# A change to a kernel

A Trainium2 kernel in Tile. Each change is traced through the code before it is run; then its result is given, and at the end why.

## The inputs

From the reference program:

~~~python
kernel_name = 'mk_gnn_preln_d1_gnn_r8_1a4c0d'
_drawn_inputs = setup_inputs
def setup_inputs(seed: int=0):
    np.random.seed(seed)
    _w = jnp.asarray
    def _rec_inputs():
        import jax
        import jax.numpy as jnp
        _gk = jax.random.key(seed)
        x = -0.0005121 + 1.001 * jax.random.normal(jax.random.fold_in(_gk, 1), (6250, 64), jnp.float32)
        _s = jax.random.randint(jax.random.fold_in(_gk, 2), (100000,), 0, 6250, jnp.int32)
        _d = jax.random.randint(jax.random.fold_in(_gk, 3), (100000,), 0, 6250, jnp.int32)
        _loop = jnp.arange(6250, dtype=jnp.int32)
        src = jnp.concatenate([_s, _d, _loop])
        dst = jnp.concatenate([_d, _s, _loop])
        _o = jnp.argsort(dst, stable=True)
        src = src[_o]
        dst = dst[_o]
        edge_attr_64 = -8.16379e-05 + 0.999858 * jax.random.normal(jax.random.fold_in(_gk, 12), (206250, 64), jnp.float32)
        return (x, src, dst, edge_attr_64)
    x, src, dst, edge_attr_64 = _rec_inputs()
    def _L0_gnn_setup():
        import jax, jax.numpy as jnp
        import numpy as np
        N_NODES = 6250
        N_EDGES = 200000
        HID = 64
        key = jax.random.key(seed)
        ks = jax.random.split(key, 8)
        node_feat = jax.random.normal(ks[0], (N_NODES, HID), dtype=jnp.float32)
        edge_feat = jax.random.normal(ks[1], (N_EDGES, HID), dtype=jnp.float32)
        src = jax.random.randint(ks[2], (N_EDGES,), 0, N_NODES, dtype=jnp.int32)
        dst = jax.random.randint(ks[3], (N_EDGES,), 0, N_NODES, dtype=jnp.int32)
        s1 = 1.0 / np.sqrt(HID)
        s2 = 1.0 / np.sqrt(2 * HID)
        W1 = jax.random.uniform(ks[4], (HID, 2 * HID), jnp.float32, -s1, s1)
        b1 = jax.random.uniform(ks[5], (2 * HID,), jnp.float32, -s1, s1)
        W2 = jax.random.uniform(ks[6], (2 * HID, HID), jnp.float32, -s2, s2)
        b2 = jax.random.uniform(ks[7], (HID,), jnp.float32, -s2, s2)
        return {'node_feat': node_feat, 'edge_feat': edge_feat, 'src': src, 'dst': dst, 'W1': W1, 'b1': b1, 'W2': W2, 'b2': b2}
    _L0_gnn_all = _L0_gnn_setup()
    _L0_gnn_in = {k: v for k, v in _L0_gnn_all.items() if k in ('W1', 'b1', 'W2', 'b2')}
    del _L0_gnn_all
    return {'x': x, 'src': src, 'dst': dst, 'edge_attr_64': edge_attr_64, 'L0_gnn_W1': _L0_gnn_in['W1'], 'L0_gnn_b1': _L0_gnn_in['b1'], 'L0_gnn_W2': _L0_gnn_in['W2'], 'L0_gnn_b2': _L0_gnn_in['b2']}
def setup_inputs(seed=0):
    import zlib
    import numpy as np
    out = dict(_drawn_inputs(seed))
    spreads = {}
    factors = {'L0_gnn_b1': 7.07, 'L0_gnn_b2': 3.761}
    for name, (base, spread) in spreads.items():
        noise = np.random.default_rng([zlib.crc32(name.encode()), seed]).standard_normal(out[name].shape)
        drawn = base * np.exp(spread * noise) if base else spread * noise
        out[name] = jnp.asarray(drawn.astype(out[name].dtype))
    for name, factor in factors.items():
        out[name] = (out[name] * factor).astype(out[name].dtype)
    return out
~~~

## The kernel

This version passes the check below. Parts that the changes do not touch are left out, as marked.

~~~python
import math
from contextlib import ExitStack
import concourse.bass as bass
import concourse.tile as tile
from concourse import mybir
from concourse.bass import ds
from concourse.masks import make_identity
from concourse._compat import with_exitstack
F32 = mybir.dt.float32
BF16 = mybir.dt.bfloat16
I32 = mybir.dt.int32
I16 = mybir.dt.int16
# ... lines 13 to 16 left out
OP = mybir.AluOpType
AX = mybir.AxisListType
PSUM = bass.MemoryType.PSUM
P = 128
N = 6250
E = 206250
D = 64
# ... lines 24 to 26 left out
J = 8
G = -(-E // (P * J))
GN = 256
GB = 2
W = 42
CN = 42
# ... lines 33 to 40 left out
assert WQ <= QP and JQ * QP == 128 and QS[-1] + WQ == CN
WR = 64
WR_BITS = 6
ACOLS = N + W + WR
GP = 24
GA = G - GP
EA = GA * P * J
JL = 4
assert (E - (G - 1) * P * J) <= P * JL and J % JL == 0
HI = 49
LO_BITS = 7
DST_BITS = 13
V = 3
SLOTS = 128
K = V * HI
NX = 14
BT = 84
BN = V * BT
NW = 22
SB = 3
ST = 6
# ... lines 62 to 68 stand in the diff
TILES = NW * BT + LAST
NWIN = TILES - NX
NS = NWIN * V
IC = -(-NWIN // P)
PC = -(-IC // 2)
FAR = 16383
NC = NS // CN
CV = CN // V
assert NC * CN == NS and BN % CN == 0 and CV * V == CN and NX == CV
RC = P // JQ
NT = -(-NC // RC)
L1 = 256
NR = GN * P * J // L1 // P
QA = 96
assert QA > GA // 2
DUMP = N + 2
A8 = 8
WS = 4
WL = 5
WE = 6
ONE = 0x38
MARK = 0x4300
EB = 36
HT = 18
# ... lines 93 to 99 stand in the diff
NEED_P = N - 31 * GP - 6
OPENING_US = 8.0
@with_exitstack
def gnn_kernel(ctx: ExitStack, tc: tile.TileContext, x, src_t, dst_t, dst_g, edge, w1, b1, w2, b2, out):
    nc = tc.nc
    start = [b * BN - (NX * V if b > SB else 0) for b in range(NW + 1)] + [NS]
    while start[-1] < N:
        start.append(min(start[-1] + BN, N))
    NB = len(start) - 1
    pairs = [(start[b + 1] - start[b]) // 2 for b in range(NB)]
    assert max(pairs) == NP and 2 * sum(pairs) == N and start[NW] + MORE == NS
    def nodes(b):
        return start[b + 1] - start[b] + (MORE if b == NW - 1 else 0)
    def columns_of_block(b):
        return BN + (MORE if b == NW - 1 else 0)
    def block_of(n):
        b = min(n // STEPS, NW - 1)
        return b, n - b * STEPS
    consts = ctx.enter_context(tc.tile_pool(name="consts", bufs=1))
    dram = ctx.enter_context(tc.tile_pool(name="dram", bufs=1, space=bass.MemoryType.DRAM))
    ps = ctx.enter_context(tc.tile_pool(name="ps", bufs=2, space=PSUM))
    work = ctx.enter_context(tc.tile_pool(name="work", bufs=2))
    small = ctx.enter_context(tc.tile_pool(name="small", bufs=1))
    table = dram.tile([HI * P, D], F32, name="table")
    packed = dram.tile([QA * 2 * P * J, 1], I32, name="packed")
    agg = consts.tile([P, ACOLS], F32, name="sums")
    h2 = consts.tile([P, HI, 2 * D], F32R, name="h2")
    kq = consts.tile([P, 2, R, 2, 2], BF16, name="kq")
    kv = consts.tile([P, R, 2, 2], BF16, name="kv")
    late = ctx.enter_context(tc.tile_pool(name="late", bufs=1))
# ... lines 130 to 134 left out
    nc.sync.dma_start(firsts_i.unsqueeze(2), dst_g.rearrange("q h (r k) -> q (h r) k", k=L1)[:, :, 0:1])
    src = pr.tile([P, (GA + GA % 2) * J], I32, name="src")
    nc.scalar.dma_start(src, src_t[:, :(GA + GA % 2) * J])
    dstn = pr.tile([P, 2, P * J], I32, name="dstn")
    nc.sync.dma_start(dstn, dst_g)
    firstp_i = small.tile([1, GP + GA % 2], I32, name="firstp_i")
    nc.scalar.dma_start(firstp_i.rearrange("o (q h k) -> o q h k", h=2, k=1),
                        dst_g[GA // 2:G // 2, :, 0:1].unsqueeze(0))
    xl = consts.tile([P, HI, D], F32, tag="x", name="xl")
# ... lines 144 to 156 left out
    ln_one = small.tile([P, 1], F32, name="ln_one")
    nc.vector.memset(ln_one, math.log(ONE) - P * math.log(256.0))
# ... lines 159 to 162 left out
    nc.gpsimd.iota(iota_hw, pattern=[[HW, IC + 1]], base=0, channel_multiplier=0,
                   allow_small_or_imprecise_dtypes=True)
    iota_v = pr.tile([P, P], F32, name="iota_v")
    nc.gpsimd.iota(iota_v, pattern=[[V, P]], base=-HW, channel_multiplier=0,
                   allow_small_or_imprecise_dtypes=True)
    nfirst = small.tile([P, IC], F32, name="nfirst")
    nc.gpsimd.iota(nfirst, pattern=[[HW, IC]], base=0, channel_multiplier=V,
# ... lines 170 to 174 left out
    iota = consts.tile([P, WR], F32, name="iota")
    nc.gpsimd.iota(iota, pattern=[[1, WR]], base=0, channel_multiplier=0,
                   allow_small_or_imprecise_dtypes=True)
    iota_a = consts.tile([P, A8], BF16, name="iota_a")
    nc.gpsimd.iota(iota_a, pattern=[[4, A8]], base=P, channel_multiplier=0,
                   allow_small_or_imprecise_dtypes=True)
    iota_w = consts.tile([P, WE], BF16, name="iota_w")
    nc.gpsimd.iota(iota_w, pattern=[[1, WE]], base=P, channel_multiplier=0,
                   allow_small_or_imprecise_dtypes=True)
    edge_w = small.tile([P, 4], F32, name="edge_w")
    for k, of in enumerate((1.0 - W, 0.5, WQ - 0.5)):
        nc.gpsimd.memset(edge_w[:, k:k + 1], of)
    needed = small.tile([1, GP], F32, name="needed")
    nc.gpsimd.iota(needed, pattern=[[31, GP]], base=NEED_P, channel_multiplier=0,
                   allow_small_or_imprecise_dtypes=True)
    begins_i = pr.tile([P, NC], I32, name="begins_i")
    nc.gpsimd.iota(begins_i, pattern=[[CV, NC]], base=P, channel_multiplier=-1)
    row_e = small.tile([1, JQ], F32, name="row_e")
    nc.gpsimd.iota(row_e, pattern=[[CQ, JQ]], base=0, channel_multiplier=0, allow_small_or_imprecise_dtypes=True)
    row_n = small.tile([1, RC, JQ], F32, name="row_n")
    for q in range(JQ):
        nc.gpsimd.iota(row_n[:, :, q], pattern=[[CN, RC]], base=QS[q], channel_multiplier=0,
                       allow_small_or_imprecise_dtypes=True)
    iota_q = small.tile([P, CQ], I16, name="iota_q")
    nc.gpsimd.iota(iota_q, pattern=[[CN, CQ]], base=CN - 1, channel_multiplier=0)
# ... lines 200 to 229 left out
    pf = ps.tile([P, IC], F32, tag="po", name="pf", bufs=1)
# ... lines 231 to 241 left out
    def gather(rows, source, index, op=OP.bypass):
# ... lines 243 to 247 left out
    def fetch_row(i):
        at = rows_at + i * L1 if i < 11 else squares_at + (i - 11) * L1
        rows_of[i] = agg[:, at:at + L1].bitcast(I32)
        gather(rows_of[i], dst_g.rearrange("q h (r k) -> (q h r) k", k=L1), row_i[:, i:i + 1])
    def seek(i0, n):
        for i in range(i0, i0 + n):
            nc.scalar.activation(agg[:, junk_at:junk_at + L1 // 2].bitcast(BF16), rows_of[i], AF.Sign,
                                 bias=nhalf[:, i:i + 1], accum_out=first[:, i, 1:2])
    def place(i0, n):
        to = first[:, i0:i0 + n, 0]
# ... lines 258 to 262 left out
    rel_p = dst_p.bitcast(F32)
# ... lines 264 to 267 left out
    cols = small.tile([P, NT + 1], F32, name="cols")
    cols_i = small.tile([P, NT], I32, name="cols_i")
    known = {}
    def chunk_starts(c0, c1, tag="po", bufs=1):
# ... lines 272 to 295 left out
        for t, of in rows:
            nc.tensor.matmul(px[:, t:t + 1], of.rearrange("o c q -> o (c q)"), ones[0:1, 0:1], start=True, stop=True)
        known["t", t0] = px
    def chunk_index(t0, t1):
        px = known.pop(("t", t0))
        nc.vector.tensor_copy(cols_i[:, t0:t1], px[:, t0:t1])
        nc.vector.tensor_scalar(cols[:, t0:t1], px[:, t0:t1], -float(CN), float(CN * EA), op0=OP.mult, op1=OP.add)
        if t0 == 0:
            nc.vector.tensor_copy(cols[:, NT:], px[:, NT:])
    pvs = {}
    dsts = {}
    def fetch_dst(t):
        dsts[t] = late.tile([P, CQ], I32, tag="dstq", bufs=2, name="dstq")
        gather(dsts[t], dst_g.rearrange("q h (k o) -> (q h k) o", o=1), cols_i[:, t:t + 1])
    def chunk_nodes(t):
        dst = dsts.pop(t)
        relq = dst.bitcast(F32)
        nc.vector.tensor_scalar(relq, dst, cols[:, NT:], float(CN * RC * t), op0=OP.subtract, op1=OP.subtract)
        nc.vector.scalar_tensor_tensor(relq, iota_q, cols[:, t:t + 1], relq, op0=OP.subtract, op1=OP.max)
        known["n", t] = relq
    def chunk_turn(t):
        relq = known.pop(("n", t)).rearrange("r (p k) -> r k p", k=JP)
        pt = ps.tile([P, JP, P], F32, tag="po", name="pdst", bufs=1)
        for k in range(JP):
            nc.tensor.transpose(pt[:, k, :], relq[:, k, :], ident)
        nc.scalar.activation(rel[:, t * RC:(t + 1) * RC].rearrange("p c q k -> p (c q) k"),
                             pt.rearrange("p k r -> p r k"), AF.Copy)
    feats = {}
    bases = {}
    bank = ps.tile([P, 512], F32, name="bank", bufs=1)
    nc.vector.memset(bank, 0.0)
    units = []
    for b in range(NW):
        c0 = start[b] // CN
        c1 = c0 + nodes(b) // CN
        units += [(b, c, min(c1 - c, GB), i) for i, c in enumerate(range(c0, c1, GB))]
    assert sum(unit[2] for unit in units) == NC
    of_block = [[u for u, unit in enumerate(units) if unit[0] == b] for b in range(NW)]
    first_edges = {}
    def load_chunk(u, k):
# ... lines 336 to 338 left out
        if k == 0:
            first_edges[u] = nc.values_load_multi_w_load_instructions(
                starts_i[0:1, c:c + n], engines=[mybir.EngineType.SP], min_val=0, max_val=G * P * J - CE,
                skip_runtime_bounds_check_because="sums of edges before, at most that by a min")[1]
            feats[u] = {}
        if k < n:
            feats[u][k] = work.tile([P, CT, D], F32, name="feat", bufs=4)
            nc.sync.dma_start(feats[u][k].rearrange("p (q k) d -> p q (k d)", q=JQ),
                              edge[ds(first_edges[u][k], CE), :].rearrange("(q p k) d -> p q (k d)", p=P, k=JP))
    def load(u):
        for k in range(GB):
# ... lines 350 to 352 left out
    def chunk_hot(u):
        _, c, n, _ = units[u]
        hot_of[u] = work.tile([P, GB, CT, WQ], F32, tag="hotf", name="hotf")
        nc.vector.tensor_tensor(hot_of[u][:, :n].rearrange("p c j w -> p (c j) w"),
                                rel[:, c:c + n].rearrange("p c q k -> p (c q k)").unsqueeze(2)
                                .to_broadcast([P, n * CT, WQ]),
                                iota[:, :WQ].unsqueeze(1).to_broadcast([P, n * CT, WQ]), op=OP.is_equal)
    def chunk_sum(u, c):
        _, _, n, i = units[u]
        at = (i * GB + c) * D
        for k in range(JP):
            for q in range(JQ):
                j = q * JP + k
                nc.tensor.matmul(bank[q * QP:q * QP + WQ, at:at + D], hot_of[u][:, c, j, :], feats[u][c][:, j, :],
                                 start=(k == 0), stop=(k == JP - 1))
        for k in range(c, c + 1 if c < n - 1 else GB):
            load_chunk(u + 2, k)
    def take_sums(b):
        n = sum(units[u][2] for u in of_block[b]) * D
        by_node[b] = spare["by_node"]
        nc.scalar.activation(by_node[b][:, :n], bank[:, :n], AF.Copy)
# ... lines 374 to 379 left out
    def ring_from(b):
        return min(c for _, _, c in ring_runs(b, 0, columns_of_block(b)))
    def at_columns(b, a, z):
        return [(u, v, c - ring_from(b)) for u, v, c in ring_runs(b, a, z)]
    def chunk_place(u):
        b, c, n, i = units[u]
        for k in range(n):
            o = (c + k) * CN - start[b]
            at = (i * GB + k) * D
            for a, z, to in at_columns(b, o, o + CN):
                nc.tensor.matmul(pvs[b][k * D:(k + 1) * D, to:to + z - a], by_node[b][:, at:at + D],
                                 select[:, a - o:z - o], start=False, stop=False)
    def tiles_of(g):
        return J if g < G - 1 else JL
    to_add = []
# ... lines 395 to 419 stand in the diff
            base_i[0:1, g - GA:g - GA + n], engines=[mybir.EngineType.DVE], min_val=0, max_val=N - 1,
            skip_runtime_bounds_check_because="clamped to 0 .. N - 1 where base_i is written")[1]
        bases.update({g + i: got[i] for i in range(n)})
    xh = xl
    stat = agg[:, stat_at:stat_at + 4 * HI].rearrange("p (k h) -> p k h", k=4)
    mean, var, rs, t = (stat[:, k, :] for k in range(4))
    thirds = [(0, 16), (16, 32), (32, HI)]
    squares = {}
    def wide(a, h0, h1):
        return a[:, h0:h1].unsqueeze(2).to_broadcast([P, h1 - h0, D])
    def norm_mean():
        nc.vector.tensor_reduce(mean, xh, AX.X, OP.add)
        nc.vector.tensor_scalar(mean, mean, 1.0 / D, None, op0=OP.mult)
    def norm_center(k):
        h0, h1 = thirds[k]
        nc.vector.tensor_tensor(xh[:, h0:h1], xh[:, h0:h1], wide(mean, h0, h1), op=OP.subtract)
        part = agg[:, squares_at + h0 * D:squares_at + h1 * D].rearrange("p (h d) -> p h d", d=D)
        nc.scalar.activation(part, xh[:, h0:h1], AF.Square)
        squares[k] = part
    def norm_var(k):
        h0, h1 = thirds[k]
        nc.vector.tensor_reduce(var[:, h0:h1], squares.pop(k), AX.X, OP.add)
    def norm_root():
        nc.vector.tensor_scalar(var, var, 1.0 / D, EPS, op0=OP.mult, op1=OP.add)
        nc.scalar.activation(t, var, AF.Sqrt)
    def norm_scale():
# ... lines 446 to 448 left out
        nc.vector.tensor_scalar(t, t, -0.5, 1.5, op0=OP.mult, op1=OP.add)
# ... lines 450 to 455 left out
    def split_upper(k):
        h0, h1 = thirds[k]
        at = squares_at + 4 * L1 + h0 * D
        upper = agg[:, at:at + (h1 - h0) * D].rearrange("p (h d) -> p h d", d=D)
        nc.vector.tensor_scalar(upper.bitcast(I32), xh[:, h0:h1].bitcast(I32), -4096, None, op0=OP.bitwise_and)
        nc.scalar.activation(h2[:, h0:h1, :D], upper, AF.Copy)
        uppers[k] = upper
    def split_lower(k):
        h0, h1 = thirds[k]
        nc.vector.tensor_tensor(h2[:, h0:h1, D:], xh[:, h0:h1], uppers.pop(k), op=OP.subtract)
    def clear(k, n):
        a, z = ACOLS * k // n, ACOLS * (k + 1) // n
        nc.scalar.activation(agg[:, a:z], zero.to_broadcast([P, z - a]), AF.Copy)
# ... lines 469 to 471 left out
    nc.scalar.activation(srcf, src, AF.Copy)
    srcv = srcf.rearrange("p (q h j) -> p q h j", h=2, j=J)
    for h in range(2):
        n = (GA + 1 - h) // 2
        pt = ps.tile([P, J, P], F32, tag="pc", name="psrc")
        for j in range(J):
            nc.tensor.transpose(pt[:n, j, :], srcv[:, :n, h, j], ident)
        nc.scalar.activation(srcl[:n, h].rearrange("q p j -> q j p"), pt[:n], AF.Copy)
    firstp = small.tile([1, GP], F32, name="firstp")
    nc.vector.tensor_copy(firstp, firstp_i[:, GA % 2:])
    pe = ps.tile([P, GP], F32, tag="po", name="pe", bufs=1)
    nc.tensor.matmul(pe, ones[0:1, :], firstp, start=True, stop=True)
    nc.scalar.activation(row2, pe, AF.Copy)
    nc.vector.tensor_scalar(begins_i, begins_i, P - 1, None, op0=OP.bitwise_and)
    nc.vector.tensor_scalar(begins, begins_i, 0, None, op0=OP.is_equal)
# ... lines 487 to 505 left out
    ring = ctx.enter_context(pools[1]).tile([P, HI, (STEPS + FRESH) * SC], F32R, name="ring")
    nc.vector.tensor_copy(identb, ident)
    w1s = consts.tile([P, HID], F32, name="w1s")
    nc.sync.dma_start(w1s[:D, :], w1)
    nc.sync.dma_start(w1s[D:, :], w1)
    w2s = consts.tile([HID, D], F32, name="w2s")
# ... lines 512 to 514 left out
    b2s = consts.tile([NP, D], F32, name="b2s")
    nc.sync.dma_start(b2s, b2.partition_broadcast(NP))
    src_p = consts.tile([P, GP * J], I32, name="src_p")
    nc.sync.dma_start(src_p, src_t[:, GA * J:])
    nc.sync.dma_start(dst_p, dst_t.rearrange("p (g j) -> p g j", j=J)[:, GA:, :])
    for e in range(J // JL):
        part, of = slice(e * P * JL // J, (e + 1) * P * JL // J), slice((G - 1) * J + e * JL, (G - 1) * J + (e + 1) * JL)
        nc.sync.dma_start(src_p[part, (GP - 1) * J:(GP - 1) * J + JL], src_t[:P * JL // J, of])
        nc.sync.dma_start(dst_p[part, GP - 1, :JL], dst_t[:P * JL // J, of])
    def table_rows(index, tmp):
        nc.vector.tensor_scalar(tmp, index, LO_BITS, None, op0=OP.logical_shift_right)
        nc.vector.tensor_scalar(index, index, P - 1, None, op0=OP.bitwise_and)
        nc.vector.scalar_tensor_tensor(index, index, float(HI), tmp, op0=OP.mult, op1=OP.add)
    def find_groups():
        nc.vector.tensor_scalar(base_i, row2[0:1, :], 0.0, float(N - 1), op0=OP.max, op1=OP.min)
        nc.vector.tensor_tensor(rel_p, dst_p, row2.unsqueeze(2).to_broadcast([P, GP, J]), op=OP.subtract)
    inside = small.tile([P, PC + 1], F32, name="inside")
    nc.vector.memset(inside, 0.0)
    words_of = {}
    def fetch_words(i0, n, p, index):
        words_of[i0] = late.tile([P, 2, SLOTS], I32, name="words", bufs=2)
        for i in range(n):
            gather(words_of[i0][:p, i, :], packed[:, :], index[i])
# ... lines 538 to 540 left out
    unpacked = {}
    def unpack(i0, n, p, base, checked):
        words = words_of.pop(i0)[:p, :n]
        code = late.tile([P, 3, 2, 2, SLOTS], I16, name="code")
        both = code[:p, 0, :, :n]
        low = words.bitcast(I16).rearrange("p i (s o) -> p i s o", o=2)[..., 0]
        node = late.tile([P, 2, SLOTS], I32, name="node")[:p, :n]
        near = late.tile([P, 2, SLOTS], I16, name="near")[:p, :n]
        upper = late.tile([P, 2, SLOTS], I16, name="upper")[:p, :n]
        def fields():
            nc.vector.tensor_scalar(both[:, 0], low, P - 1, None, op0=OP.bitwise_and)
            nc.vector.tensor_scalar(upper, low, LO_BITS, (1 << DST_BITS - LO_BITS) - 1,
                                    op0=OP.logical_shift_right, op1=OP.bitwise_and)
            nc.vector.tensor_scalar(node, words, DST_BITS, None, op0=OP.logical_shift_right)
        def offsets():
            for i in range(n):
                nc.vector.tensor_scalar(near[:, i], node[:, i], base[:, i:i + 1], float(V + 1),
                                        op0=OP.subtract, op1=OP.min)
            nc.vector.tensor_scalar(near, near, -1.0, float(HI), op0=OP.max, op1=OP.mult)
        def columns_of():
            nc.vector.tensor_tensor(both[:, 1], near, upper, op=OP.add)
            nc.vector.tensor_scalar(near[:checked], both[:checked, 1].bitcast(U16), float(K), 0.0, op0=OP.is_lt,
                                    op1=OP.add, accum_out=inside[:checked, (i0 + 1) // 2:(i0 + 1) // 2 + 1])
        def digits():
            nc.vector.tensor_scalar(code[:p, 1, :, :n], both, 0x1c, MARK, op0=OP.bitwise_and, op1=OP.bitwise_or)
            nc.vector.tensor_scalar(code[:p, 2, :, :n], both, 5, MARK, op0=OP.logical_shift_right, op1=OP.bitwise_or)
            nc.vector.tensor_scalar(both, both, 3, MARK, op0=OP.bitwise_and, op1=OP.bitwise_or)
# ... lines 568 to 597 stand in the diff
    SX = (SB + 1) * BT - NX
    def columns(i):
        a, z = i * P, min(i * P + P, NWIN)
        mid = min(max(SX, a), z)
        return [(u - a, v - a, u + o) for u, v, o in ((a, mid, 0), (mid, z, NX)) if u < v]
    second_n = consts.tile([1, NX], I32, name="second_n")
    second_b = small.tile([NX, 1], F32, name="second_b")
    flags = {}
    def second_flags():
        ends = small.tile([P, IC + 1], F32, name="ends")
        nc.vector.memset(ends[:, IC:], float(EA))
        nc.vector.tensor_scalar(ends[:, :IC], first[:, :, 0], float(EA), None, op0=OP.min)
        pn = ps.tile([P, IC], F32, tag="po", name="pnext", bufs=1)
        nc.tensor.matmul(pn, shift[:, P:], ends[:, :IC], start=True, stop=False)
        nc.tensor.matmul(pn, shift[:, :P], ends[:, 1:], start=False, stop=True)
        flag = small.tile([P, IC], BF16, name="flag")
        nc.vector.scalar_tensor_tensor(flag, pn, -float(SLOTS), ends[:, :IC], op0=OP.add, op1=OP.is_gt)
        flags["ends"], flags["flag"] = ends, flag
    def second_ranks():
        flag, ends = flags["flag"], flags["ends"]
        prk = ps.tile([P, IC], F32, tag="po", name="prk", bufs=1)
        nc.tensor.matmul(prk, below, flag, start=True, stop=False)
        for i in range(IC - 1):
            nc.tensor.matmul(prk[:, i + 1:], onesb, flag[:, i:i + 1].to_broadcast([P, IC - 1 - i]),
# ... lines 622 to 624 left out
        of = fl[:, 2:4, :].rearrange("p a i -> p i a")
        nc.vector.tensor_scalar(of[:, :, 0], nfirst, float(V), None, op0=OP.add)
        nc.vector.tensor_scalar(of[:, :, 1], ends[:, :IC], float(SLOTS), float(EA), op0=OP.add, op1=OP.min)
        nc.vector.tensor_scalar(one, nfirst, float(DUMP), None, op0=OP.subtract)
        nc.vector.scalar_tensor_tensor(rank, prk, 1.0, flag, op0=OP.add, op1=OP.mult)
        pick = late.tile([P, IC, NX], F32, tag="part", name="pick")
        nc.vector.tensor_tensor(pick, rank.unsqueeze(2).to_broadcast([P, IC, NX]),
                                iota[:, 1:NX + 1].unsqueeze(1).to_broadcast([P, IC, NX]), op=OP.is_equal)
        flags["pick"], flags["of"], flags["one"] = pick, of, one
    def second_words():
        pick, of, one = flags["pick"], flags["of"], flags["one"]
        pxn = ps.tile([P, 2 + NX], F32, tag="po", name="pxn", bufs=1)
        px, pn = pxn[:, :2], pxn[:, 2:]
        for i in range(IC):
            nc.tensor.matmul(px[:NX, :], pick[:, i, :], of[:, i, :], start=(i == 0), stop=(i == IC - 1))
        for i in range(IC):
            nc.tensor.matmul(pn[:1, :], one[:, i:i + 1], pick[:, i, :], start=(i == 0), stop=(i == IC - 1))
        second_i = small.tile([NX, 1], I32, name="second_i")
        nc.vector.tensor_copy(second_i, px[:NX, 1:2])
        nc.vector.tensor_scalar(second_b, px[:NX, 0:1], float(V), None, op0=OP.subtract)
        nc.vector.tensor_scalar(second_n, pn[:1, :], float(DUMP), float(DUMP), op0=OP.add, op1=OP.min)
        queue.insert(0, (WORDS_US / 2, lambda: fetch_words(2 * PC, 1, NX, [second_i[:, :]])))
# ... lines 647 to 650 left out
    def outside(k):
        over = ps.tile([P, 512], F32, tag="po", name="over", bufs=1)[:, :GP * J]
        nc.scalar.activation(over, rel_p.rearrange("p g j -> p (g j)"), AF.Relu, scale=1.0 if k else -1.0,
                             bias=edge_w[:, 0:1] if k else 0.0, accum_out=bad[:, k:k + 1])
    def inside_rel(n):
# ... lines 656 to 658 left out
        over = ps.tile([P, 512], F32, tag="po", name="over", bufs=1)[:, :m]
        nc.scalar.activation(over, a, AF.Sign, scale=-1.0 if k else 1.0, bias=edge_w[:, 1 + k:2 + k],
                             accum_out=bad[:, 2 + n:3 + n])
    def limits():
        nc.vector.tensor_reduce(sums_of[:, 0:1], bad[:, :2], AX.X, OP.add)
        nc.vector.tensor_reduce(sums_of[:, 1:2], inside, AX.X, OP.add)
        nc.vector.tensor_reduce(sums_of[:, 2:3], bad[:, 2:], AX.X, OP.add)
        nc.vector.tensor_tensor(needed, row2[0:1, :], needed, op=OP.is_lt)
        nc.vector.tensor_reduce(found[:, 3:4], needed, AX.X, OP.max)
        pb = ps.tile([P, 3], F32, tag="po", name="pb", bufs=1)
# ... lines 669 to 671 left out
    def limits_found():
        pb = known.pop("b")
# ... lines 674 to 676 left out
        nc.vector.tensor_reduce(found[:, 4:5], found[:, :4], AX.X, OP.add)
        nc.vector.tensor_copy(odd_i, found[:, 4:5])
    made = [0, 0]
    NSTEP = -(-TILES // ST)
    codes = {}
    hots = {}
    def encode(k):
        c, n = k * EB % R, min(EB, TILES - k * EB)
        at = work.tile([P, EB, 2, A8], BF16, name="at", bufs=1)
        of = work.tile([P, EB, 2, WE], BF16, name="of", bufs=1)
        for to, iota_k, m, key in ((at, iota_a, A8, kq[:, 0]), (of, iota_w, WE, kq[:, 1])):
            nc.vector.tensor_tensor(
                to[:, :n].rearrange("s i k (m o) -> s (i k) m o", o=2),
                iota_k.rearrange("s (m o) -> s m o", o=2).unsqueeze(1).to_broadcast([P, 2 * n, m // 2, 2]),
                key[:, c:c + n].rearrange("s i k o -> s (i k) o").unsqueeze(2).to_broadcast([P, 2 * n, m // 2, 2]),
                op=OP.is_equal)
        pairs_of = of[:, :n].rearrange("s i k (m o) -> s (i k) m o", o=2)
        nc.vector.tensor_tensor(pairs_of, pairs_of, kv[:, c:c + n].rearrange("s i k o -> s (i k) o").unsqueeze(2)
                                .to_broadcast([P, 2 * n, WE // 2, 2]), op=OP.mult)
        codes[k] = at, of
    def rows_of_tiles(j):
# ... lines 698 to 701 left out
        at, of = codes[j * HT // EB]
        o, n = j * HT % EB, min(HT, TILES - j * HT)
        hot = work.tile([P, HT, (WS + WL) * A8], I32, name="hot")
# ... lines 705 to 710 left out
    def count(n):
        t0, m = n * ST, min(ST, TILES - n * ST)
        hot = hots[t0 // HT]
# ... lines 714 to 721 left out
        to = ring[:, :, c:c + m * V]
# ... lines 723 to 730 left out
            pvs[b] = ps.tile([P, 512], F32, tag="pv", name="pv")[:, :columns_of_block(b)]
# ... lines 732 to 734 left out
    after = consts.tile([P, HI * D], F32, tag="x", name="after")
    XB = 4
    spare = {}
    at = [0]
    def cut(n):
        at[0] += n
        assert at[0] <= HI * D
        return after[:, at[0] - n:at[0]]
    kept = [(b, min(b + XB, NW), b // XB % 2) for b in range(0, NW, XB)] + [(NW, NB, 2)]
    xs = [cut(n * 2 * D)[:NP].rearrange("p (b k d) -> p b k d", b=n, k=2) for n in (XB, XB, NB - NW)]
    xs_of = {b: xs[slot][:, b - b0] for b0, b1, slot in kept for b in range(b0, b1)}
    hids = [cut(BN)]
    spare["sum_p"] = cut(GB * W).rearrange("p (b w) -> p b w", b=GB)
    spare["by_node"] = cut(columns_of_block(NW - 1) // CN * D)
    tail = spare["by_node"][:, 3 * GB * D:3 * GB * D + NX * V]
    assert 3 * GB * D + NX * V <= columns_of_block(NW - 1) // CN * D
    hids.append(spare["by_node"][:, :BN])
    hots_p = [cut(J * W) for _ in range(GB)]
    hids.append(hots_p[0][:, :BN])
    spare["hotp"] = [a.rearrange("p (j w) -> p j w", j=J) for a in hots_p]
    SECONDS = [(SB + 1) * STEPS + FRESH + 1 + k for k in range(-(-NX // 2))]
    def add_products(b):
        pv = pvs.pop(b)
        n = nodes(b)
        for a, z, c in at_columns(b, 0, n):
            to = agg[:, start[b] + a:start[b] + z]
            nc.vector.tensor_tensor(to, to, pv[:, c:c + z - a], op=OP.add)
        if b == SB:
            for a, z, c in at_columns(b, n, n + NX * V):
                nc.vector.tensor_copy(tail[:, a - n:z - n], pv[:, c:c + z - a])
    def add_seconds(k):
        n = min(2, NX - k)
        node = nc.values_load_multi_w_load_instructions(
            second_n[0:1, k:k + n], engines=[mybir.EngineType.DVE], min_val=0, max_val=DUMP,
            skip_runtime_bounds_check_because="sums of a node's number and 0, at most DUMP by a min")[1]
        for j in range(n):
            to = agg[:, ds(node[j], V)]
            nc.vector.tensor_tensor(to, to, tail[:, (k + j) * V:(k + j + 1) * V], op=OP.add)
    def residual(g):
        b0, b1, slot = kept[g]
        b = b0
        while b < b1:
# ... lines 777 to 779 left out
            to = xs[slot][:, b - b0:z - b0]
            if pairs[b] < NP:
                nc.vector.memset(to[pairs[b] // 64 * 64:], 0.0)
            nc.sync.dma_start(to[:pairs[b]], x[start[b]:start[z], :].rearrange("(b p k) d -> p b k d", p=pairs[b], k=2))
            b = z
    def add_b2(g):
        b0, b1, slot = kept[g]
        n = 2 * (b1 - b0)
        to = xs[slot][:, :b1 - b0].rearrange("p b k d -> p (b k) d")
        nc.vector.tensor_tensor(to, to, b2s.unsqueeze(1).to_broadcast([NP, n, D]), op=OP.add)
    outs = {}
    def mlp_hidden(b, k=0):
        n = start[b + 1] - start[b]
        made[b >= NW] = start[b + 1]
        ph = ps.tile([P, BN], F32, tag="pc" if k else "po", name="ph", bufs=2 if k else 1)
        nc.tensor.matmul(ph[:, :n], w1s, agg[:, start[b]:start[b + 1]], start=True, stop=True)
        outs[b] = hids[k]
        nc.scalar.activation(outs[b][:, :n], ph[:, :n], AF.Relu, bias=b1s)
    def mlp_product(b, k=0):
        hid = outs[b]
        po = ps.tile([P, 2, D], F32, tag="pc" if k else "po", name="po", bufs=2 if k else 1)
        for k in range(2):
            nc.tensor.matmul(po[:pairs[b], k, :], hid[:, k:2 * pairs[b]:2], w2s, start=True, stop=True)
        outs[b] = po
    def mlp_add(b):
        y = xs_of[b][:pairs[b]]
        nc.vector.tensor_tensor(y, outs.pop(b)[:pairs[b]], y, op=OP.add)
    def mlp_store(b):
        nc.sync.dma_start(out[start[b]:start[b + 1], :].rearrange("(p k) d -> p k d", k=2), xs_of[b][:pairs[b]])
    parts_of = {}
    def load_h(g):
        parts_of[g] = work.tile([P, J, D], F32, name="pfeat", bufs=4)
        n = tiles_of(g)
        rows = edge[g * P * J:g * P * J + P * n, :].rearrange("(p e j) d -> e p (j d)", e=J // n, j=n)
        for e in range(J // n):
            nc.sync.dma_start(parts_of[g][e * P * n // J:(e + 1) * P * n // J, :n].rearrange("p j d -> p (j d)"),
                              rows[e])
    queue = []
    pool = [0.0]
    def fetch_h(g):
        if g not in parts_of:
            load_h(g)
        for j in range(tiles_of(g)):
            queue.append((GATHER_US, lambda j=j: gather(
                parts_of[g][:, j, :], table[:, :], src_p[:, (g - GA) * J + j:(g - GA) * J + j + 1], OP.add)))
        queue.append((0.0, lambda: fetched.setdefault(g, pool[0])))
    fetched = {}
    def pool_until(us):
        while queue and pool[0] <= us:
            cost, f = queue.pop(0)
# ... lines 830 to 841 stand in the diff
    for i in range(11, IC):
        fetch_row(i)
    place(6, 3)
    chunk_starts(0, 2 * RC, "pc", 2)
    src_hi = late.tile([P, GP * J], I32, tag="part", name="src_hi")
    table_rows(src_p, src_hi)
    for f in unpack_pair(0):
        f()
    chunk_rows(0, 2 * RC)
    load(0)
    chunk_quarters(0, 2)
    chunk_columns(0, 2, "pc", 2)
    turn(0, P, columns(0))
    seek(9, 3)
    norm_scale()
# ... lines 857 to 862 left out
    for g in range(GA + 2, GA + 4):
        load_h(g)
    rows_of_tiles(0)
    before = {
        1: [lambda: seek(12, 3), lambda: chunk_nodes(0)],
        2: [lambda: [fetch_h(g) for g in range(GA, GA + 4)], lambda: chunk_turn(0)],
# ... lines 869 to 876 left out
        15: [second_ranks],
        17: [second_words],
        77: [lambda: chunk_starts(2 * RC, NC)],
        79: [lambda: chunk_rows(2 * RC, NC)],
        80: [lambda: chunk_quarters(2, NT)],
        83: [lambda: chunk_columns(2, NT)],
        85: [lambda: chunk_index(2, NT)],
        100: [lambda: outside(0), lambda: outside(1)],
        (NW - 1) * STEPS + 8: [limits],
        (NW - 1) * STEPS + 9: [limits_found],
    }
    for k in range(4):
        before.setdefault(11 + k, []).append(lambda k=k: clear(k, 4))
    for n in range(2 * RP):
        before.setdefault(104 + 14 * n, []).append(lambda n=n: inside_rel(n))
# ... lines 892 to 916 stand in the diff
        n = 32 if t == 1 else n + 8
        before.setdefault(n, []).append(lambda t=t: chunk_nodes(t))
        before.setdefault(n + 1, []).append(lambda t=t: chunk_turn(t))
    def clock(n):
        return n * HEAD_US if n < STEPS else STEPS * HEAD_US + (n - STEPS) * STEP_US
    for g in range(len(kept)):
        n = 40 + 4 * g if g < 2 else 60 if kept[g][2] == 2 else (XB * g - 1) * STEPS + 8
        before.setdefault(n, []).append(lambda g=g: residual(g))
        before.setdefault(min(n + 12, NSTEP - 1), []).append(lambda g=g: add_b2(g))
    ready = []
    queued = set()
# ... lines 928 to 946 stand in the diff
        def f():
            add_sums()
            for m in range(NW + 1, NB):
                if (start[m + 1] + 30) * (E / N) <= upto * P * J and m not in queued:
                    queued.add(m)
                    ready.append(m)
        at_step(n, f)
    PART = [0, 0, 6, 10, 16, 23, 30, 36, 43, HI]
    assert len(PART) == FRESH + 1
    for n in range(NSTEP):
        b, s = block_of(n)
        for f in before.get(n, []):
            f()
        count(n)
        if n % (HT // ST) == 1 or n == 0:
            rows_of_tiles(n // (HT // ST) + 1) if n else None
        if b and 1 <= s < FRESH:
            products(b - 1, PART[s], PART[s + 1])
        if b and s == FRESH:
            add_products(b - 1)
            if b - 1 > SB:
                ready.append(b - 1)
        if n in SECONDS:
            k = SECONDS.index(n)
# ... lines 971 to 984 stand in the diff
            pool_until(clock(n) + LAND_US)
    pool_until(2 * NSTEP * STEP_US)
    for n in sorted(later):
        for f in later[n]:
            f()
    add_sums()
    b = NW - 1
    take_sums(b)
    ends = [m for m in range(NW + 1, NB) if m not in queued and
            (start[m + 1] + 30) * (E / N) <= h_next * P * J] + ready
    queued.update(ends)
    at = 0
    pieces = []
    for u in of_block[b]:
        pieces.append(lambda u=u: chunk_place(u))
    for m in ends:
        pieces += [lambda f=f, m=m: f(m) for f in (mlp_hidden, mlp_product)]
        pieces.append(lambda m=m: [mlp_add(m), mlp_store(m)])
    for f in pieces:
        products(b, at, min(at + 4, 44))
        at = min(at + 4, 44)
        f()
# ... lines 1007 to 1013 stand in the diff
    last = [b] + [m for m in range(NW, NB) if m not in queued]
    assert len(last) <= 3
    for k, m in enumerate(last):
        mlp_hidden(m, k)
    for k, m in enumerate(last):
        mlp_product(m, k)
    for m in last:
        mlp_add(m)
        mlp_store(m)
    for g in range(GA, G):
        assert done_at[g] <= 31 * (g - GA) + NEED_P, (g, done_at[g], 31 * (g - GA) + NEED_P)
    order.__exit__(None, None, None)
    odd = nc.values_load(odd_i, min_val=0, max_val=4)
    with tc.If(odd > 0):
        nc.vector.memset(agg, 0.0)
        firsts_of = work.tile([P, G], F32, tag="hot", name="firsts_of")
        bases_of = work.tile([1, G], I32, tag="hot", name="bases_of")
# ... lines 1031 to 1034 left out
        wides = [work.tile([1, G], dt, tag="hotf", name="wides") for dt in (F32, I32)]
        for which in (OP.min, OP.max):
# ... lines 1037 to 1039 left out
            diag2 = work.tile([P, P, 2], F32, tag="pfeat", bufs=4, name="diag2")
            nc.vector.tensor_tensor(diag2, ident.unsqueeze(2).to_broadcast([P, P, 2]),
                                    top[:, :, 0].unsqueeze(1).to_broadcast([P, P, 2]), op=OP.mult)
            pe2 = ps.tile([P, GN], F32, tag="po", name="pe2", bufs=1)
            nc.tensor.matmul(pe2, ones, diag2.rearrange("p q h -> p (q h)"), start=True, stop=True)
            if which == OP.min:
                nc.vector.tensor_copy(firsts_of, pe2[:, :G])
                nc.vector.tensor_scalar(bases_of, firsts_of[0:1, :], 0.0, float(N - 1), op0=OP.max, op1=OP.min)
        nc.vector.tensor_tensor(wides[0], pe2[0:1, :G], firsts_of[0:1, :], op=OP.subtract)
        nc.vector.tensor_scalar(wides[1], wides[0], float(WR), None, op0=OP.add)
        nc.vector.tensor_scalar(wides[1], wides[1], WR_BITS, None, op0=OP.arith_shift_right)
        with tc.For_i(0, G, 1) as g:
            feat = work.tile([P, J, D], F32, tag="pfeat", bufs=4, name="feat2")
            hsrc = work.tile([P, J, D], F32, tag="pfeat", bufs=4, name="hsrc")
            nc.sync.dma_start(feat.rearrange("p j d -> p (j d)"),
                              edge.rearrange("(g p j) d -> g p (j d)", p=P, j=J)[ds(g, 1), :, :]
                              .rearrange("o p f -> (o p) f"))
            index = work.tile([P, J], I32, name="index", bufs=1)
            nc.sync.dma_start(index, src_t[:, ds(g * J, J)])
            index_hi = work.tile([P, J], I32, name="index_hi", bufs=1)
            table_rows(index, index_hi)
            dst_1 = work.tile([P, J], I32, name="dst_1", bufs=1)
            nc.sync.dma_start(dst_1, dst_t[:, ds(g * J, J)])
            left = work.tile([P, J], F32, name="left", bufs=1)
            nc.vector.tensor_tensor(left, dst_1, firsts_of[:, ds(g, 1)].to_broadcast([P, J]), op=OP.subtract)
            for j in range(J):
                gather(hsrc[:, j, :], table[:, :], index[:, j:j + 1])
            first_n = nc.values_load(bases_of[0:1, ds(g, 1)], engines=[mybir.EngineType.DVE],
                                     min_val=0, max_val=N - 1)
            more = nc.values_load(wides[1][0:1, ds(g, 1)], min_val=0, max_val=N // WR + 1)
            with tc.For_i(0, more, 1) as w:
                hot = work.tile([P, J, WR], F32, tag="pfeat", bufs=4, name="hotr")
                nc.vector.tensor_tensor(hot, left.unsqueeze(2).to_broadcast([P, J, WR]),
                                        iota.unsqueeze(1).to_broadcast([P, J, WR]), op=OP.is_equal)
                nc.vector.tensor_scalar(left, left, float(WR), None, op0=OP.subtract)
                pr2 = ps.tile([D, WR], F32, tag="po", name="pr2", bufs=1)
                for j in range(J):
                    nc.tensor.matmul(pr2, feat[:, j, :], hot[:, j, :], start=(j == 0), stop=False)
                    nc.tensor.matmul(pr2, hsrc[:, j, :], hot[:, j, :], start=False, stop=(j == J - 1))
                at_n = nc.s_assert_within(first_n + w * WR, 0, N + W - 1)
                nc.vector.tensor_tensor(agg[:D, ds(at_n, WR)], agg[:D, ds(at_n, WR)], pr2, op=OP.add)
        for b in range(NB):
# ... lines 1082 to 1085 left out
            for f in (mlp_hidden, mlp_product, mlp_add, mlp_store):
                f(b)
def kernel(x, src, dst, edge_attr_64, L0_gnn_W1, L0_gnn_b1, L0_gnn_W2, L0_gnn_b2):
# ... lines 1089 to 1092 left out
    src_t = np.full(G * P * J, N, src.dtype)
# ... lines 1094 to 1096 left out
    edge_p = np.zeros((G * P * J, D), edge.dtype)
    edge_p[:E] = edge
    def by_tiles(a):
        return np.ascontiguousarray(a[:G * P * J].reshape(G, P, J).transpose(1, 0, 2).reshape(P, G * J))
# ... lines 1101 to 1112 left out
    args = [nc.dram_tensor(f"in_{k}", a.shape, mybir.dt.from_np(a.dtype), kind="ExternalInput").ap()
            for k, a in arrays.items()]
    args.append(nc.dram_tensor("out_y", (N, D), F32, kind="ExternalOutput").ap())
# ... lines 1116 to 1119 left out
~~~

## The check

Each version is built for the chip and then run in the instruction-level simulator with its race detector on. The run must end, and the outputs must be finite and agree with the reference within bounds. A version can fail by a data race, a semaphore race, a deadlock, NaN or inf, wrong values, a read of memory that it has not written, or a refusal by the build. The simulator fills memory that was never written with NaN and refuses most reads of bytes that still belong to an earlier tile. Tile gives a tile its slot at its first write; tiles of one tag take their slots in the order in which the code first writes them, while other ready work may be reordered; a deadlock over slots is found when the kernel is built.

## Change 1, to the kernel above

~~~diff
--- before.py
+++ after.py
@@ -62,7 +62,13 @@
 STEPS = BT // ST
 FRESH = 9
 SC = ST * V
-TURNS = (0, 7)
+TURNS = (2, 8, 12)
+TURN = ((0, "k"), (1, "0"), (2, "1"), (2, "v"), (3, "p"))
+CHUNKS = ((7, 9), (10, 11), (13, 14))
+TAKE = 1
+PLACE = 3
+GROUPS = (3, 12)
+LAYERS = {9: 2, 13: 1}
 LAST = 14
 MORE = V * LAST
 assert NW % 2 == 0 and MORE <= FRESH * SC
@@ -93,7 +99,7 @@
 R = 7 * EB
 assert EB % HT == 0 and HT % ST == 0 and 32 * WS == P and 32 * WL >= K
 HEAD_US = 1.7
-STEP_US = 1.4
+STEP_US = 1.28
 GATHER_US = 2.0
 WORDS_US = 1.7
 LAND_US = 4.0
@@ -395,25 +401,22 @@
     done_at = [0] * G
     def add_sums():
         for g, pa in to_add:
-            for b in range(min(GB, G - g)):
-                done_at[g + b] = max(made)
-                to = agg[:, ds(bases.pop(g + b), W)]
-                nc.vector.tensor_tensor(to, to, pa[:, b, :], op=OP.add)
+            done_at[g] = max(made)
+            to = agg[:, ds(bases.pop(g), W)]
+            nc.vector.tensor_tensor(to, to, pa, op=OP.add)
         to_add.clear()
-    def sum_groups(g, tiles):
-        m = len(tiles)
-        pa = bank[:, 512 - GB * W:].rearrange("p (b w) -> p b w", b=GB)
-        for b in range(m):
-            hot = spare["hotp"][b]
-            n = tiles_of(g + b)
-            nc.vector.tensor_tensor(hot[:, :n], rel_p[:, g - GA + b, :n].unsqueeze(2).to_broadcast([P, n, W]),
-                                    iota[:, :W].unsqueeze(1).to_broadcast([P, n, W]), op=OP.is_equal)
-            for j in range(n):
-                k = j % 2 * D
-                nc.tensor.matmul(pa[k:k + D, b, :], tiles[b][:, j, :], hot[:, j, :],
-                                 start=(j < 2), stop=(j >= n - 2))
-        sum_p = spare["sum_p"]
-        nc.scalar.activation(sum_p[:, :m], pa[:, :m], AF.Copy)
+    def sum_group(g, tiles):
+        b = g % GB
+        pa = bank[:, 512 - GB * W:].rearrange("p (b w) -> p b w", b=GB)[:, b, :]
+        hot = spare["hotp"][b]
+        n = tiles_of(g)
+        nc.vector.tensor_tensor(hot[:, :n], rel_p[:, g - GA, :n].unsqueeze(2).to_broadcast([P, n, W]),
+                                iota[:, :W].unsqueeze(1).to_broadcast([P, n, W]), op=OP.is_equal)
+        for j in range(n):
+            k = j % 2 * D
+            nc.tensor.matmul(pa[k:k + D, :], tiles[:, j, :], hot[:, j, :], start=(j < 2), stop=(j >= n - 2))
+        sum_p = spare["sum_p"][:, b, :]
+        nc.scalar.activation(sum_p, pa, AF.Copy)
         to_add.append((g, sum_p))
     def read_bases(g, n):
         got = nc.values_load_multi_w_load_instructions(
@@ -568,30 +571,46 @@
             for i in range(n):
                 unpacked[i0 + i] = code[:p, :, :, i].bitcast(BF16)
         return fields, offsets, columns_of, digits
-    def turn(i, p, cols):
-        code = unpacked.pop(i)
-        pk = ps.tile([P, 512], F32, tag="pv", name="pk")
-        pw = ps.tile([P, 512], F32, tag="po", name="pw", bufs=1)
-        pk = pk.rearrange("s (q i k) -> s q i k", q=2, k=2)
-        pw = pw[:, :2 * P].rearrange("s (i k) -> s i k", k=2)
+    turned = {}
+    def turn_keys(i, p):
+        code = unpacked[i]
+        pk = ps.tile([P, 512], F32, tag="pv", name="pk").rearrange("s (q i k) -> s q i k", q=2, k=2)
         for k in range(2):
             for q in range(2):
                 nc.tensor.matmul(pk[:, q, :p, k], code[:, q + 1, k], identb[:p, :p], start=True, stop=True)
+        turned["k", i] = pk
+    def turn_values(i, p):
+        code = unpacked.pop(i)
+        pw = ps.tile([P, 512], F32, tag="po", name="pw", bufs=1)[:, :2 * P].rearrange("s (i k) -> s i k", k=2)
+        for k in range(2):
             nc.tensor.matmul(pw[:, :p, k], code[:, 0, k], identb[:p, :p], start=True, stop=True)
+        turned["v", i] = pw
+    def in_ring(cols):
         for a, z, col in cols:
             while a < z:
-                at = col % R
-                n = min(z - a, R - at)
-                for q in range(2):
-                    nc.scalar.activation(
-                        kq[:, q, at:at + n].rearrange("s i k o -> s (i k) o"),
-                        pk[:, q, a:a + n].rearrange("s i k -> s (i k)").unsqueeze(2).to_broadcast([P, 2 * n, 2]),
-                        AF.Copy)
-                nc.scalar.activation(
-                    kv[:, at:at + n].rearrange("s i k o -> s (i k) o"),
-                    pw[:, a:a + n].rearrange("s i k -> s (i k)").unsqueeze(2).to_broadcast([P, 2 * n, 2]),
-                    AF.Exp, bias=ln_one, scale=math.log(256.0))
+                n = min(z - a, R - col % R)
+                yield a, n, col % R
                 a, col = a + n, col + n
+    def key_copies(i, q, cols):
+        pk = turned["k", i] if q == 0 else turned.pop(("k", i))
+        for a, n, at in in_ring(cols):
+            nc.scalar.activation(
+                kq[:, q, at:at + n].rearrange("s i k o -> s (i k) o"),
+                pk[:, q, a:a + n].rearrange("s i k -> s (i k)").unsqueeze(2).to_broadcast([P, 2 * n, 2]),
+                AF.Copy)
+    def value_powers(i, cols):
+        pw = turned.pop(("v", i))
+        for a, n, at in in_ring(cols):
+            nc.scalar.activation(
+                kv[:, at:at + n].rearrange("s i k o -> s (i k) o"),
+                pw[:, a:a + n].rearrange("s i k -> s (i k)").unsqueeze(2).to_broadcast([P, 2 * n, 2]),
+                AF.Exp, bias=ln_one, scale=math.log(256.0))
+    def turn(i, p, cols):
+        turn_keys(i, p)
+        turn_values(i, p)
+        for q in range(2):
+            key_copies(i, q, cols)
+        value_powers(i, cols)
     def unpack_pair(i0):
         n = min(2, IC - i0)
         return unpack(i0, n, P, nfirst[:, i0:i0 + n], min(P, NWIN - i0 * P) if n == 1 else P)
@@ -830,12 +849,10 @@
             pool[0] += cost
             f()
     def features_h(g):
-        n = min(GB, G - g)
-        read_bases(g, n)
-        sum_groups(g, [parts_of.pop(g + b) for b in range(n)])
-        for b in range(n):
-            if g + 4 + b < G:
-                fetch_h(g + 4 + b)
+        read_bases(g, 1)
+        sum_group(g, parts_of.pop(g))
+        if g + 4 < G:
+            fetch_h(g + 4)
     fetch_pair(0)
     for g in range(GA, GA + 2):
         load_h(g)
@@ -892,25 +909,32 @@
     def deadline(c):
         return c // EB * EB // ST - HT // ST - 1
     turns = {}
+    def encoded(n):
+        return ((n + 2) * ST // EB + 1) * EB
     def unpack_later(n, f):
         fs = []
         before.setdefault(n, []).append(lambda: fs.extend(f()))
         for k in range(4):
             before.setdefault(n + k, []).append(lambda k=k: fs[k]())
+    def turn_later(n, i, p, cols):
+        for k, f in TURN:
+            turns.setdefault(n + k, []).append(
+                {"k": lambda: turn_keys(i, p), "v": lambda: turn_values(i, p), "0": lambda: key_copies(i, 0, cols),
+                 "1": lambda: key_copies(i, 1, cols), "p": lambda: value_powers(i, cols)}[f])
     for i in range(1, IC):
         c0, c1 = columns(i)[0][2], columns(i)[-1][2] + columns(i)[-1][1] - columns(i)[-1][0]
-        n = max(n for n in range(deadline(c0)) if n % STEPS in TURNS)
-        assert c1 - R <= n // (EB // ST) * EB, (i, n)
+        n = min((n for n in range(deadline(c0) + 1 - TURN[-1][0]) if n % STEPS in TURNS and c1 - R <= encoded(n + 1)),
+                key=lambda n: (TURNS.index(n % STEPS), -n))
         if i > 1 and i % 2 == 0:
             before.setdefault(max(n - 20, 3), []).append(lambda i=i: i > 2 and queue.insert(
                 0, (WORDS_US * 2, lambda: fetch_pair(i))))
             unpack_later(n - 4, lambda i=i: unpack_pair(i))
         assert n <= (NW - 1) * STEPS + 7
-        turns.setdefault(n, []).append(lambda i=i: turn(i, P, columns(i)))
+        turn_later(n, i, P, columns(i)); print("turn",i,n,n%STEPS)
     n = 25
-    assert n < deadline(SX)
+    assert n + TURN[-1][0] <= deadline(SX)
     unpack_later(n - 4, lambda: unpack(2 * PC, 1, NX, second_b, NX))
-    turns.setdefault(n, []).append(lambda: turn(2 * PC, NX, [(0, NX, SX)]))
+    turn_later(n, 2 * PC, NX, [(0, NX, SX)])
     for t in range(1, NT):
         n = 18 if t == 1 else 80 + 4 * t
         before.setdefault(n, []).append(lambda t=t: queue.insert(0, (GATHER_US, lambda: fetch_dst(t))))
@@ -928,19 +952,19 @@
     later = {}
     def at_step(step, f, *a):
         later.setdefault(step, []).append(lambda: f(*a))
-    def mlp(m, n):
-        for k, f in ((0, mlp_hidden), (2, mlp_product), (3, mlp_add), (4, mlp_store)):
+    def mlp(m, n, late):
+        for k, f in zip((0, late, late + 1, late + 2), (mlp_hidden, mlp_product, mlp_add, mlp_store)):
             at_step(n + k, f, m)
     for b in range(NW):
         n = b * STEPS
-        for u, s in zip(of_block[b], (6, 9, 12) if b < NW - 1 else (5, 8, 11, 14)):
-            at_step(n + s - 1, chunk_hot, u)
+        for u, at_c in zip(of_block[b], CHUNKS if b < NW - 1 else ((5, 6), (8, 9), (11, 12), (14,))):
+            at_step(n + at_c[0] - 1, chunk_hot, u)
             for c in range(units[u][2]):
-                at_step(n + s + c, chunk_sum, u, c)
+                at_step(n + at_c[c], chunk_sum, u, c)
         if b < NW - 1:
-            at_step(n + STEPS, take_sums, b)
+            at_step(n + STEPS + TAKE, take_sums, b)
             for u in of_block[b]:
-                at_step(n + STEPS + 2, chunk_place, u)
+                at_step(n + STEPS + PLACE, chunk_place, u)
     h_next = GA
     def add_later(n):
         upto = h_next
@@ -971,14 +995,14 @@
             add_seconds(2 * k)
             if 2 * k + 2 >= NX:
                 ready[:0] = range(SB + 1)
-        if s in (2, 9) and ready:
-            mlp(ready.pop(0), n)
+        if s in LAYERS and ready:
+            mlp(ready.pop(0), n, LAYERS[s])
         for f in later.pop(n, []) + turns.pop(n, []):
             f()
         if n >= 3:
-            if s in (5, 11) and h_next < G and fetched.get(min(h_next + 1, G - 1), 1e9) + LAND_US <= clock(n):
+            if s in GROUPS and h_next < G and fetched.get(h_next, 1e9) + LAND_US <= clock(n):
                 features_h(h_next)
-                h_next = min(h_next + GB, G)
+                h_next += 1
                 add_later(n + 3)
             if n == 3:
                 pool[0] = clock(n - 1) + OPENING_US
@@ -1007,7 +1031,7 @@
     products(b, at, 44)
     while h_next < G:
         features_h(h_next)
-        h_next = min(h_next + GB, G)
+        h_next += 1
     products(b, 44, HI)
     add_products(b)
     add_sums()
~~~

### Trace

1. The diff in order.
- Constants: `TURNS` becomes (2, 8, 12). `TURN`, `CHUNKS`, `TAKE`, `PLACE`, `GROUPS` and `LAYERS` are new, and `STEP_US` is 1.28.
- `add_sums` and `sum_group` handle one group at a time, in half `b = g % GB` of the `bank` columns, `hotp` and `sum_p`.
- `turn` splits into `turn_keys` (PSUM tag `pv`), `turn_values` (tag `po`, one slot), `key_copies` and `value_powers`.
- `features_h` reads, sums and fetches one group.
- `encoded` and `turn_later` spread one turn over four steps; a `print` is added.
- `mlp`, the chunk schedule, `take_sums` and `chunk_place` move to other steps.
- The tail loop advances `h_next` by one.

2. Geometry. `STEPS` = 84/6 = 14 and `R` = 252. `TILES` = 22·84+14 = 1862, `NWIN` = 1848, `IC` = 15, `PC` = 8, `SX` = 4·84−14 = 322. `deadline(c)` = c//36·6 − 4, and a turn starts at n ≤ deadline − 3.

3. Which n does each turn get?
- i=1: columns 128..256, deadline 14, n ≤ 11; `TURNS.index` prefers remainder 2, so n=2.
- i=2: columns 256..322 and 336..398, deadline 38, n ≤ 35. c1−R = 146 needs `encoded(n+1)` ≥ 180, so n ≥ 21, and n=30.
- i=3: c0=398, window 39..59, n=58. i=4: window 63..77, n=72. i=14: c0=1806, deadline 296, n=282, below 301.

The windows hold 15 or more steps, so `min` has candidates. The upper ends grow by at least 18, so no two turns share n.

4. Does the key ring lose live columns? For i=2, `key_copies` q=0 runs at step 31, when `encoded(31)` = 216, and the overwritten columns end at 146. For i=1, columns 252..255 wrap to 0..3, with `encoded(3)` = 36. At the other end, `value_powers` of i=2 comes at 33, before 38. The conditions `c1 - R <= encoded(n + 1)` and `deadline(c0) + 1 - TURN[-1][0]` close this, as far as the left-out call of `encode` agrees with `encoded`.

5. Are there too many `pv` tiles? `products` at s=1 begins a block's tile, and `add_products` at s=9 ends it. A `pk` at s=2 lives to s=4. The one of the second windows, at n=25 (s=11), lives to 27 (s=13). Two slots suffice.

6. `code` has one slot: `code = late.tile([P, 3, 2, 2, SLOTS], I16, name="code")` in a pool with `bufs=1`. The second windows unpack at 21..24. Their turn starts at 25: keys at 25, copy 0 at 26, copy 1 and `turn_values` at 27. The pair 2,3 unpacks at n−4 = 26..29. At step 26 `fields()` makes the first write of the new `code`, through `both[:, 0]`, while the old `code` still has its reader `code[:, 0, k]` in `turn_values` at 27. Previously the whole second turn was at 25, and pair 2 began at 35−4 = 31.

7. Is that a cycle? `fields` (VectorE, step 26) needs the slot, which is freed by the value matmuls (TensorE, step 27). If VectorE keeps code order, `chunk_hot` of the third unit of block 1, at 14+13−1 = 26, stands behind `fields`. `chunk_sum` at 27 reads that hot tile and stands before `turn_values` on TensorE, because `later.pop(n, []) + turns.pop(n, [])` puts later work first. So `fields` waits for `turn_values`, which is behind `chunk_sum`, which waits for `chunk_hot`, which is behind `fields`: closed in code order. By data alone it is open: `turn_values` needs only the old `code`, `identb` and a `po` slot, and a scheduler free to move it ahead would escape.

8. Does the printed code fix the order? `order.__exit__(None, None, None)` ends a context before the conditional block; its opening is left out, so what it imposes cannot be read. The name fits code order being held through the steps.

9. The `po` slot also has one buffer. `chunk_columns(2, NT)` at 83 leaves `known["t", t0] = px`, read by `chunk_index(2, NT)` at 85. Does another `po` tile start between them? `SECONDS` ends at 4·14+10+6 = 72, where `ready[:0] = range(SB + 1)` fills the list. Step 79 has s=9 and takes one block; step 83 has s=13, so `LAYERS` starts `mlp_hidden` at 83, with `ph` in tag `po`. That first write must wait for VectorE's copy at 85. In code order, TensorE stops at `ph`, so `count(84)` never issues. Whether VectorE's work before 85 needs that count lies in left-out lines. Previously s=2 and s=9 gave 79 and 86, outside 83..85. This may be a second place that depends on reordering.

10. `pw` crosses from n+2 to n+3, that is s=4 to s=5. Late turns: i=5 has n=100, so 102 to 103; printed `po` users at 100, 101 and 104 miss it. For i=1 it is 4 to 5, where entries of `before` are left out.

11. `sum_group`: with n=8, `start=(j < 2)` opens partitions 0..63 and 64..127 in half b. The Trainium skill's PSUM page says `first_mm` clears bits over the bank's written quadrants, so another open group there would lose its sum. Each group's matmuls are written consecutively, and `chunk_sum` likewise completes its k loop before leaving. Neither group is open when the other starts in code order.

12. `sum_p` half b is reused two groups later. Groups come at s=3 and 12, and `add_later(n + 3)` adds at 6 and 15. `bases.pop(g)` matches `read_bases(g, 1)`. A load of one value already occurs in `load_chunk`, since the last block has 7 chunks. `pfeat` holds g..g+3, and g+4 is fetched after the pop: four slots suffice.

13. Chunks: sums of block b end at s=14, `take_sums` follows at 15, `chunk_place` at 17, and the next `chunk_sum` at 21. `take_sums` writes 384 columns, below `tail` at 384. In `mlp`, the product at s=11 precedes the hidden at s=13, so `hids[0]` is free.

14. The final assertion: GA = 178, `NEED_P` = 5500, so group g's limit is 31g − 18. `made` for late blocks obeys start+30 ≤ 33·h_next·(128·8/33)/… ; that expression is wrong. The code's test gives start ≤ 31.03·h_next − 30, which is under the limit. It holds.

15. Weighing. Values, ring, bank and accumulation close. What stays open are two single-slot tags whose next tile is now first written before the former tile's last reader: `code` at 26 against 27, and `po` at 83 against 85. Under code order the first is a complete wait cycle, found when the kernel is built; under free reordering both dissolve. The forecast is a deadlock over the slot of `code`, with a pass as the alternative.

Verdict before the run: it deadlocks (chance of passing: 36 in 100).

### Result

The version deadlocked.

~~~text
DeadlockException: Deadlock detected!
Tile code_1124 (needed by I-1128, InstTensorScalarPtr from kernel.py::554) is waiting for a slot of tag 'code' (without tag= or offset=, a tile's tag is its name) of pool 'late' (bufs=1); all of that tag's slots are held by code_963.
Tile pfeat_1155 (needed by I-1156, InstDMACopy from kernel.py::834) is waiting for a slot of tag 'pfeat' (without tag= or offset=, a tile's tag is its name) of pool 'work' (bufs=4); all of that tag's slots are held by pfeat_336, pfeat_338, pfeat_446, pfeat_448.
If the tiles on a line above must be live at the same time, raise bufs= for their tag or give some of them another tag.
  line 1140, in kernel: with tile.TileContext(nc) as tc:
~~~

## Trying a fix

Step 6 found it: code_963 belongs to the second windows, read until 27; code_1124 is pair 2,3's, first written at 26 by I-1128. pfeat_1155 waits downstream. The repair can put that write after the last read. Step 9's `po` overlap, 83 to 85, is the same slip.

~~~diff
--- before.py
+++ after.py
@@ -897,6 +897,5 @@
         79: [lambda: chunk_rows(2 * RC, NC)],
         80: [lambda: chunk_quarters(2, NT)],
-        83: [lambda: chunk_columns(2, NT)],
-        85: [lambda: chunk_index(2, NT)],
+        83: [lambda: chunk_columns(2, NT), lambda: chunk_index(2, NT)],
         100: [lambda: outside(0), lambda: outside(1)],
         (NW - 1) * STEPS + 8: [limits],
@@ -929,10 +928,10 @@
             before.setdefault(max(n - 20, 3), []).append(lambda i=i: i > 2 and queue.insert(
                 0, (WORDS_US * 2, lambda: fetch_pair(i))))
-            unpack_later(n - 4, lambda i=i: unpack_pair(i))
+            unpack_later(n - 3, lambda i=i: unpack_pair(i))
         assert n <= (NW - 1) * STEPS + 7
         turn_later(n, i, P, columns(i)); print("turn",i,n,n%STEPS)
-    n = 25
+    n = 24
     assert n + TURN[-1][0] <= deadline(SX)
-    unpack_later(n - 4, lambda: unpack(2 * PC, 1, NX, second_b, NX))
+    unpack_later(n - 3, lambda: unpack(2 * PC, 1, NX, second_b, NX))
     turn_later(n, 2 * PC, NX, [(0, NX, SX)])
     for t in range(1, NT):
~~~

The second windows still unpack at 21 to 24, but `turn_values` reads their code at 26; pair 2,3 first writes at 27. `digits` at step n still precedes `turn_keys` at n. With `chunk_index` at 83, px is read before `mlp_hidden` writes `ph`. No slots are added. A left-out `po` or `pv` user, or a later wait hidden by this deadlock, remains the risk; printed users clear the shifted steps, so a pass is more likely. Chance of passing: 77 in 100.

The patched version deadlocked.

~~~text
DeadlockException: Deadlock detected!
Tile feat_1405 (needed by I-1406, InstDMACopy from kernel.py::352) is waiting for a slot of tag 'feat' (without tag= or offset=, a tile's tag is its name) of pool 'work' (bufs=4); all of that tag's slots are held by feat_1089, feat_1122, feat_1189, feat_1226.
Tile hot_1432 (needed by I-1433, InstTensorTensor from kernel.py::725) is waiting for a slot of tag 'hot' (without tag= or offset=, a tile's tag is its name) of pool 'work' (bufs=2); all of that tag's slots are held by hot_1281, hot_1359.
Tile pdst_1324 (needed by I-1325, InstMatmult from kernel.py::326) is waiting for a slot of tag 'po' of pool 'ps' (bufs=1); all of that tag's slots are held by pw_1318.
If the tiles on a line above must be live at the same time, raise bufs= for their tag or give some of them another tag.
  line 1139, in kernel: with tile.TileContext(nc) as tc:
~~~

### A second try, on top of the first

The first fault is gone: no line names `code`. Another deadlock, likely hidden by it, now shows. The line on `pdst_1324` is TensorE's first transpose in `chunk_turn`; `pw_1318` holds the one `po` slot. For i=2, n=30, so change 1's `TURN` writes pw at 32 and reads it in `value_powers` at 33. But `n = 32 if t == 1 else n + 8` puts `chunk_turn(1)` into `before` at 33, ahead of `turns`. The transposes wait for the powers, which on ScalarE stand behind that call's copy, which waits for the transposes. The lines on `feat_1405` and `hot_1432` likely follow from the stalled TensorE. The repair must keep `chunk_turn(1)` outside 32..33's gap. Starting at 31 puts it in `before` at 32, ahead of `turn_values`. The later calls, at 97, 101 and so on, miss the gaps at 102..103.

~~~diff
--- before.py
+++ after.py
@@ -938,5 +938,5 @@
         n = 18 if t == 1 else 80 + 4 * t
         before.setdefault(n, []).append(lambda t=t: queue.insert(0, (GATHER_US, lambda: fetch_dst(t))))
-        n = 32 if t == 1 else n + 8
+        n = 31 if t == 1 else n + 8
         before.setdefault(n, []).append(lambda t=t: chunk_nodes(t))
         before.setdefault(n + 1, []).append(lambda t=t: chunk_turn(t))
~~~

At 32, `pdst` is written and copied before `pw` takes the slot, and `pw` is then read at 33 with no printed `po` user between. Chunk nodes at 31 still follow the fetch queued at 18 by many steps, and `rel` is filled earlier than before. No tile or slot is added. A later deadlock or race in steps never reached so far is the remaining risk, since left-out lines also use `po`. A pass is more likely than not. Chance of passing: 76 in 100.

The patched version passed the check.

The run confirms the deadlock's cure for the check; the patched version was not run on a chip. It gives up two steps between `chunk_columns` and `chunk_index`, and one of four between the unpack's start and the keys. That `po` at 83 to 85 "is the same slip" rests on left-out lines; no run tested its hunk alone. Nor did a run prove that `pfeat_1155` "waits downstream". The debugging `print` remains.

## Why change 1 failed

A single-slot tag is free for its next tile when the last access to the former tile, read or write, is done, and where the engines keep code order that access must not stand, on its engine, behind work that waits for the next tile. The rule comes from `bufs=1` and the message. Before the change, the whole second turn at 25, against the next unpack at 31, protected `code`.

The same rule decides the second fault, in `po`. There the whole turn of a window group, powers included, used to sit in one step, so no call from `before` could come between the write of `pw` and its last read. Spread over steps, the tile is held across the start of the next step, where `before` runs ahead of `turns`. A user of `po` placed there closes the loop when its reader stands ahead of the powers on ScalarE, as the copy in `chunk_turn(1)` does.

On a chip. The build stops while the instructions are being ordered, so no program exists and nothing reaches a chip.

The trace in hindsight. Steps 6 and 7 decided the first fault and hold: the write at 26, the read at 27, and the loop through `chunk_hot` and `chunk_sum`.

Step 3 says "The windows hold 15 or more steps"; for i=1 the range is 0..11, which is 12 steps. `TURNS` still gives n=2, so nothing follows from it. Step 15 leaves two single-slot places open, but there is a third, which step 10 also passed over: for i=2, `pw` crosses from 32 to 33, where `chunk_turn(1)` comes first. The first try missed it too, and its run reported it.

Step 8 leaned on a name, the opening of `order` being left out; the results show that the reordering which would have opened either loop did not happen. In step 9, "`count(84)` never issues" goes too far: TensorE would stop there for good only if VectorE's copy at 85 needs later TensorE work, which the step itself leaves to left-out lines. No run of this document settles it, since the first try moved `chunk_index` before any run reached that step. Step 4 rested on the left-out call of `encode`; the patched version passed with the same ring condition.

To carry over. When one block of work on a single-slot tile is spread over later steps, recompute the last access of each tile and the first write of the next, for hard-coded placements such as `n = 25` or `n = 32` too. Then follow the engines' code order between the two, inside a step as well as across steps. A tag with more slots asks the same of the tile that needs a slot while all of them are held.
